# A change to a kernel

A Trainium2 kernel in raw Bass. Each change is traced through the code before it is run; then its result is given, and at the end why.

## The inputs

From the reference program:

~~~python
kernel_name = 'mk_gnn_preln_d1_gnn_r8_fca230'
_drawn_inputs = setup_inputs
def setup_inputs(seed: int=0):
    np.random.seed(seed)
    _w = jnp.asarray
    def _rec_inputs():
        import jax
        import jax.numpy as jnp
        _gk = jax.random.key(seed)
        x = -0.000202 + 1 * jax.random.normal(jax.random.fold_in(_gk, 1), (6250, 64), jnp.float32)
        _s = jax.random.randint(jax.random.fold_in(_gk, 2), (100000,), 0, 6250, jnp.int32)
        _d = jax.random.randint(jax.random.fold_in(_gk, 3), (100000,), 0, 6250, jnp.int32)
        _loop = jnp.arange(6250, dtype=jnp.int32)
        src = jnp.concatenate([_s, _d, _loop])
        dst = jnp.concatenate([_d, _s, _loop])
        _o = jnp.argsort(dst, stable=True)
        src = src[_o]
        dst = dst[_o]
        edge_attr_64 = -5.16925e-05 + 1.00005 * jax.random.normal(jax.random.fold_in(_gk, 11), (206250, 64), jnp.float32)
        return (x, src, dst, edge_attr_64)
    x, src, dst, edge_attr_64 = _rec_inputs()
    def _L0_gnn_setup():
        import jax, jax.numpy as jnp
        import numpy as np
        N_NODES = 12500
        N_EDGES = 200000
        D = 64
        key = jax.random.key(seed)
        ks = jax.random.split(key, 7)
        x = jax.random.normal(ks[0], (N_NODES, D), dtype=jnp.float32)
        edge_index = jax.random.randint(ks[1], (2, N_EDGES), 0, N_NODES, dtype=jnp.int64)
        edge_attr = jax.random.normal(ks[2], (N_EDGES, D), dtype=jnp.float32)
        s = 1.0 / np.sqrt(D)
        W1 = jax.random.normal(ks[3], (D, D), dtype=jnp.float32) * s
        b1 = jnp.zeros((D,), dtype=jnp.float32)
        W2 = jax.random.normal(ks[4], (D, D), dtype=jnp.float32) * s
        b2 = jnp.zeros((D,), dtype=jnp.float32)
        return {'x': x, 'edge_index': edge_index, 'edge_attr': edge_attr, 'W1': W1, 'b1': b1, 'W2': W2, 'b2': b2}
    _L0_gnn_all = _L0_gnn_setup()
    _L0_gnn_in = {k: v for k, v in _L0_gnn_all.items() if k in ('W1', 'b1', 'W2', 'b2')}
    del _L0_gnn_all
    return {'x': x, 'src': src, 'dst': dst, 'edge_attr_64': edge_attr_64, 'L0_gnn_W1': _L0_gnn_in['W1'], 'L0_gnn_b1': _L0_gnn_in['b1'], 'L0_gnn_W2': _L0_gnn_in['W2'], 'L0_gnn_b2': _L0_gnn_in['b2']}
def setup_inputs(seed=0):
    import zlib
    import numpy as np
    out = dict(_drawn_inputs(seed))
    spreads = {'L0_gnn_b1': (0.0, 0.8), 'L0_gnn_b2': (0.0, 0.8)}
    factors = {}
    for name, (base, spread) in spreads.items():
        noise = np.random.default_rng([zlib.crc32(name.encode()), seed]).standard_normal(out[name].shape)
        drawn = base * np.exp(spread * noise) if base else spread * noise
        out[name] = jnp.asarray(drawn.astype(out[name].dtype))
    for name, factor in factors.items():
        out[name] = (out[name] * factor).astype(out[name].dtype)
    return out
~~~

## The kernel

This version passes the check below. Parts that the changes do not touch are left out, as marked.

~~~python
from contextlib import ExitStack
import numpy as np
import concourse.bass as bass
from concourse import mybir
from concourse.alu_op_type import AluOpType as ALU
ACT = mybir.ActivationFunctionType
F32 = mybir.dt.float32
I32 = mybir.dt.int32
U8 = mybir.dt.uint8
AX_X = mybir.AxisListType.X
P = 128
D = 64
EPS = 1e-5
ROW_BYTES = 4 * D
N_NODES = 6250
N_EDGES = 206250
NODES_PER_PART = -(-N_NODES // P)
NODES_PAD = NODES_PER_PART * P
GROUP = 7
N_GROUPS = NODES_PER_PART // GROUP
assert N_GROUPS * GROUP == NODES_PER_PART
TILES_PER_CHUNK = 13
CHUNK = TILES_PER_CHUNK * P
N_CHUNKS = -(-N_EDGES // CHUNK)
EDGES_PAD = N_CHUNKS * CHUNK
SLOTS = 4
PAIR = 2
PAIRS = SLOTS // PAIR
# ... lines 29 to 33 left out
BLOCK = 64
ENDS = 2
SEGMENT_STEPS = 3
# ... lines 37 to 43 stand in the diff
FIRST_PART_TURN = 2
LOOP_PARTS = TURNS - FIRST_PART_TURN
# ... lines 46 to 55 left out
PE_MAX = 4
# ... lines 57 to 60 left out
CAND = GROUP
ROWS_AT = (28, 16)
ROWS_A_LOAD = 16
ROW_TILES = (TURNS - 1) * PAIRS * sum(ROWS_AT) // P
def row_chunk(k):
    half = -(-P * (k + 1) // sum(ROWS_AT)) - 1
    return half // PAIRS + 1, half % PAIRS * PAIR + (k + 1) % PAIR
ROW_CHUNKS = [row_chunk(k) for k in range(ROW_TILES)]
PE_SPARED = ROW_CHUNKS[2::5]
assert (TURNS - 1, SLOTS - 1) not in ROW_CHUNKS and len(set(ROW_CHUNKS)) == ROW_TILES
assert len(PE_SPARED) % PE_MAX == 0
# ... lines 72 to 80 stand in the diff
SCALE = 2048.0
# ... lines 82 to 88 stand in the diff
    return TILES_PER_CHUNK - pe_tiles(t, u) - row_tiles(t, u)
def pe_before(t, u, i=0):
    return sum(pe_tiles(c // SLOTS, c % SLOTS) for c in range(t * SLOTS + u)) + i
def pool_through(t, u):
    return sum(pool_tiles(k, u) for k in range(t + 1))
# ... lines 94 to 97 left out
    before = [turn for turn, slot in ROW_CHUNKS[:k] if slot == u]
    return before[-1] * SLOTS + u if before else None
def cand_bank(t, u, i):
    return pe_before(t, u, i) % CAND_BANKS
def bank_uses_before(t, u, i):
    before = pe_before(t, u, i)
    return before - CAND_BANKS + 1 if before >= CAND_BANKS else None
# ... lines 105 to 111 stand in the diff
    key_table = nc.dram_tensor("key_table", [P, P * PE_MAX], F16, kind="Internal").ap()
    with ExitStack() as ctx:
        def sb(name, shape, dt=F32):
# ... lines 115 to 124 stand in the diff
        part_out = sb("part_out", [2 * D, PART // 2])
# ... lines 126 to 133 stand in the diff
        root_seen = sb("root_seen", [P, 1])
        part_ends_i = sb("part_ends_i", [P, N_CHUNKS], I32)
# ... lines 136 to 140 left out
        eps_col = sb("eps_col", [P, 1])
        iota_i = sb("iota_i", [P, P], I32)
        iota_p = sb("iota_p", [P, 1], I32)
        iota_f = sb("iota_f", [P, P])
        iota_pf = sb("iota_pf", [P, 1])
        ident = sb("ident", [P, P])
# ... lines 147 to 160 left out
        idx_all = sb("idx_all", [P, N_CHUNKS, TILES_PER_CHUNK], I32)
# ... lines 162 to 170 left out
        msg = parts[:, 0, :, :].rearrange("p d r -> p (d r)").rearrange("p (r d) -> p r d", d=D)
        rows_of = parts.rearrange("p k d r -> p k (d r)").rearrange("p k (r d) -> p k r d", d=D)
        ends = [sb(f"ends{u}", [P, ENDS, D]) for u in range(SLOTS)]
        onehot = [sb(f"onehot{u}", [P, ENDS, WIN]) for u in range(SLOTS)]
        src_k = sb("src_k", [P, P * PE_MAX], I32)
# ... lines 176 to 182 stand in the diff
        key_bias = sb("key_bias", [P, KEY_BLOCKS])
        hot_bias = sb("hot_bias", [P, 1])
        table_hi = sb("table_hi", [P, KEY_BLOCKS, D, CAND], F16)
        table_lo = sb("table_lo", [P, KEY_BLOCKS, D, CAND], F16)
        key_pair = [sb(f"key_pair{h}", [P, PAIR, P * PE_MAX], F16) for h in range(PAIRS)]
        key = [key_pair[u // PAIR][:, u % PAIR, :] for u in range(SLOTS)]
        keyhot = [sb(f"keyhot{i}", [P, KEY_BLOCKS, P * PE_MAX], F16) for i in range(2)]
        quot_k = [keyhot[0][:, 2 * i:2 * i + 2, :].rearrange("p a e -> p (a e)").bitcast(F32) for i in range(2)]
# ... lines 191 to 205 left out
        stray_hot = keyhot[0][:, 0:4, :].rearrange("p a e -> p (a e)")[:, 0:2 * TILES_PER_CHUNK * BLOCK].bitcast(F32) \
            .rearrange("p (r w) -> p r w", w=BLOCK)
        ps_edge = ctx.enter_context(nc.psum_tensor("ps_edge", [P, 2 * BANK], F32))
        ps = [ctx.enter_context(nc.psum_tensor(f"ps{i}", [P, BANK], F32)) for i in range(2)] + \
# ... lines 210 to 219 stand in the diff
        part_ends_made = sem("part_ends_made")
        weights_loaded = sem("weights_loaded")
        consts_made = sem("consts_made")
# ... lines 223 to 229 stand in the diff
        summed_sq = sem("summed_sq")
        std_ready = sem("std_ready")
        h_ready = sem("h_ready")
        h_stored = sem("h_stored")
        turned = sem("turned")
        turned_copied = sem("turned_copied")
        outside_ready = sem("outside_ready")
        outside_counted = sem("outside_counted")
# ... lines 238 to 244 stand in the diff
        table_hi_made = sem("table_hi_made")
        table_made = sem("table_made")
        key_loaded = [sem(f"key_loaded{h}") for h in range(PAIRS)]
# ... lines 248 to 251 left out
        first_idx_loaded = sem("first_idx_loaded")
# ... lines 253 to 257 left out
        gathered = [sem(f"gathered{u}") for u in range(SLOTS)]
# ... lines 259 to 264 left out
        key_bias_made = sem("key_bias_made")
        key_distances = sem("key_distances")
# ... lines 267 to 273 stand in the diff
        g_gathered = sem("g_gathered")
        g_summed = sem("g_summed")
# ... lines 276 to 293 left out
        def slot_rows(t, u):
            shift = 1 - row_tiles(t, u)
            return gath_wide[u][:, shift:shift + TILES_PER_CHUNK, :]
        def gather_rows(rows, idx, tiles, signal, released=None):
            for r in range(tiles):
                if released is not None and r in released:
                    nc.gpsimd.wait_ge(cands_ready, released[r])
                nc.gpsimd.indirect_dma_start(
                    out=rows[:, r, :], out_offset=None, in_=h_table,
                    in_offset=bass.IndirectOffsetOnAxis(ap=idx[:, r:r + 1], axis=0),
                ).then_inc(signal, 16)
        def first(t):
            return isinstance(t, int) and t == 0
# ... lines 307 to 317 left out
        def scatter_ends(u, bank, signal):
            for k in range(ENDS):
                last = nc.tensor.matmul(bank[k * D:(k + 1) * D, :], ends[u][:, k, :], onehot[u][:, k, :],
                                        start=True, stop=True)
            last.then_inc(signal, 1)
        def scatter_strays(bank, signal):
            for r in range(TILES_PER_CHUNK):
                half = slice(r % 2 * D, r % 2 * D + D)
                last = nc.tensor.matmul(bank[half, 0:BLOCK], msg[:, r, :], stray_hot[:, r, :], start=(r < 2),
                                        stop=(r >= TILES_PER_CHUNK - 2))
# ... lines 328 to 337 stand in the diff
            layer_of(agg[:, MARGIN + nodes:MARGIN + nodes + n], n, out, done)
        def layer_of(nodes, n, out, done):
            for half in range(2):
                last = nc.tensor.matmul(out[half * D:(half + 1) * D, :], w1_sb[:, :],
                                        nodes[:, half * (n // 2):(half + 1) * (n // 2)], start=True, stop=True)
            last.then_inc(done, 1)
        def first_relu(out, bank, ready):
            nc.scalar.activation(out, bank, ACT.Relu, bias=b1_sb[:, 0:1]).then_inc(ready, 1)
        def second_layer(z1, out, done):
            for half in range(2):
                rows = slice(half * D, (half + 1) * D)
                last = nc.tensor.matmul(out[rows, :], w2_sb[rows, :], z1[rows, :], start=True, stop=True)
            last.then_inc(done, 1)
        def add_residual(out, x, bank, ready):
            nc.vector.scalar_tensor_tensor(out=out, in0=bank, scalar=b2_sb[:, 0:1], in1=x, op0=ALU.add,
                                           op1=ALU.add).then_inc(ready, 1)
# ... lines 354 to 357 left out
        def end_bank(part, layer):
            start, stop = END_PARTS[part - LOOP_PARTS]
            return ps_cand[2 * (part - LOOP_PARTS) + layer][:, 0:(stop - start) // 2]
        def first_end_layer(part, done):
            first_layer(END_PARTS[part - LOOP_PARTS][0], END_PARTS[part - LOOP_PARTS][1] - END_PARTS[part - LOOP_PARTS][0],
                        end_bank(part, 0), done)
# ... lines 364 to 373 stand in the diff
            for g in range(N_GROUPS):
                sp.wait_ge(h_ready, g + 1)
                sp.dma_start(h_store[:, g, :], h_a[:, group_rows(g), :].rearrange("p b d -> p (b d)")
                             ).then_inc(h_stored, 16)
            sp.wait_ge(keys_made, 1)
            sp.dma_start(key_table, key_h[:, :]).then_inc(keys_stored, 16)
            sp.wait_ge(keys_stored, 16)
            for h in range(1, PAIRS):
                sp.dma_start(key_pair[h][:, :, :].rearrange("p c e -> p (c e)"),
                             key_table[h * PAIR:(h + 1) * PAIR].rearrange("c e -> (c e)").partition_broadcast(P)
                             ).then_inc(key_loaded[h], 16)
# ... lines 385 to 448 left out
            with sp.If(flag > 0):
                with sp.Fori(0, N_CHUNKS) as c:
# ... lines 451 to 453 left out
                    sp.dma_start(edge_pair[0][:, 0:1, :, :], edges_t[:, bass.ds(c, 1), :, :]).then_inc(g_edge_loaded, 16)
                sp.wait_ge(out_stored, 16 * N_PARTS)
                with sp.Fori(0, LOOP_PARTS) as k:
                    sp.dma_start(part_x[:, :], x_t[:, bass.ds(k * (PART // 2), PART // 2)]).then_inc(again_loaded, 16)
                    sp.wait_ge(again_out, k + 1)
                    sp.sem_inc(store_begun, 1)
                    sp.dma_start(out[:, bass.ds(k * (PART // 2), PART // 2)], part_out[:, :]).then_inc(again_stored, 16)
                    sp.wait_ge(again_stored, k * 16 + 16)
                    sp.sem_inc(store_begun, 1)
# ... lines 463 to 467 left out
        def _(pool):
            nc.gpsimd.iota(iota_i[:, :], [[1, P]], base=0, channel_multiplier=0).then_inc(iota_made, 1)
            nc.gpsimd.iota(iota_p[:, :], [[0, 1]], base=0, channel_multiplier=1).then_inc(iota_made, 1)
            nc.gpsimd.iota(key_iota_i[:, :], [[P, KEY_BLOCKS]], base=0, channel_multiplier=1).then_inc(iota_made, 1)
            part_ends = part_ends_i[:, :].rearrange("p (t u) -> p t u", u=SLOTS)
            nc.gpsimd.iota(part_ends[:, :, 0:1], [[PART, TURNS], [0, 1]], base=-PART, channel_multiplier=0
# ... lines 474 to 497 stand in the diff
                pool.wait_ge(summed, t * SLOTS + (u + 1))
                n, m, k = pool_tiles(t, u), pe_tiles(t, u), row_tiles(t, u)
                released = {i * n // m: pe_before(t, u, i) + 1 for i in range(m)}
                if not alone(t, u):
                    gather_rows(slot_rows(t, u)[:, k:, :], idx_all[:, t * SLOTS + u, k:], n, gathered[u], released)
                    return
                early = n - END_LATE
                gather_rows(slot_rows(t, u)[:, m:, :], idx_all[:, t * SLOTS + u, m:], early, gathered[u],
                            {r: count for r, count in released.items() if r < early})
                gather_rows(slot_rows(t, u)[:, END_EARLY:, :], idx_all[:, t * SLOTS + u, END_EARLY:], END_LATE, gathered_late,
# ... lines 508 to 517 stand in the diff
                with pool.Fori(0, N_CHUNKS) as c:
                    pool.wait_ge(g_free, c + 1)
                    pool.wait_ge(g_idx_loaded, c * 16 + 16)
                    pool.sem_inc(slot_taken, 1)
                    gather_rows(gath[0], idx_again, TILES_PER_CHUNK, g_gathered)
# ... lines 523 to 560 stand in the diff
                                     ACT.Copy, scale=SCALE).then_inc(table_hi_made, 1)
                if g == KEYS_BEHIND:
                    spread_keys()
            def zero_odd_half():
                act.wait_ge(ident_made, 1)
                nc.scalar.activation(agg[D:2 * D, :], iota_f[D:2 * D, 0:1].to_broadcast([D, AGG_COLS]), ACT.Copy,
                                     scale=0.0).then_inc(odd_half_zeroed, 1)
            agg_rows = agg[0:D, MARGIN:MARGIN + NODES_PAD].rearrange("d (a p b) -> d a b p", a=N_GROUPS, b=GROUP)
            def copy_turned(g):
                for k, n in enumerate(TURN_ROWS):
                    b = sum(TURN_ROWS[:k])
                    act.wait_ge(turned, g * len(TURN_ROWS) + k + 1)
                    nc.scalar.activation(agg_rows[:, g, b:b + n, :],
                                         ps[turn_bank(g, k)][0:D, 0:n * P].rearrange("d (b p) -> d b p", p=P),
                                         ACT.Copy).then_inc(turned_copied, 1)
            def copy_edges(t, u):
                if u % PAIR == 0 or first(t):
                    act.wait_ge(edge_loaded[u // PAIR], t * 16 + 16)
                nc.scalar.activation(edge_near, edge[u], ACT.Copy).then_inc(edge_copied, 1)
            def key_differences(t, u):
                n = pe_tiles(t, u) * P
                if u % PAIR == 0 or first(t):
                    act.wait_ge(key_loaded[u // PAIR], t * 16 + 16)
                if u >= 2 or not first(t):
                    act.wait_ge(cands_ready, pe_before(*back(t, u, 1)) + CANDS_FREE)
                for a in range(KEY_BLOCKS):
                    last = nc.scalar.activation(keyhot[u % 2][:, a, 0:n], key[u][:, P * PE_MAX - n:], ACT.Abs,
                                                bias=key_bias[:, a:a + 1])
# ... lines 589 to 595 stand in the diff
                key_differences(t, u)
                key_hots(t, u)
# ... lines 598 to 615 stand in the diff
            act.wait_ge(weights_loaded, 16 * WEIGHT_LOADS)
# ... lines 617 to 643 left out
        def _(dve):
            steps = [0]
            def then(ins):
                steps[0] += 1
                ins.then_inc(dve_step, 1)
                dve.wait_ge(dve_step, steps[0])
            nc.vector.memset(ones_col[:, :], 1.0)
            nc.vector.memset(hot_bias[:, :], 1.0 / SCALE)
            nc.vector.memset(eps_col[:, :], EPS).then_inc(consts_made, 1)
            dve.wait_ge(iota_made, 3)
            nc.vector.tensor_copy(key_iota[:, :], key_iota_i[:, :])
            nc.vector.tensor_scalar(key_bias[:, :], key_iota_i[:, :], -1.0, None, ALU.mult).then_inc(key_bias_made, 1)
            nc.vector.tensor_copy(iota_pf[:, :], iota_p[:, :])
# ... lines 657 to 666 stand in the diff
                return nc.vector.tensor_scalar(out, steps_of[1], -ROUND, None, ALU.add)
# ... lines 668 to 680 stand in the diff
                                        ALU.add).then_inc(summed_sq, 1)
            def inverse(half, groups):
                j = slice(groups[0] * GROUP, (groups[-1] + 1) * GROUP)
                dve.wait_ge(std_ready, half + 1)
# ... lines 685 to 695 stand in the diff
                square_sums(g)
            for g in range(N_GROUPS - FIRST_HALF - 1, FIRST_HALF):
                scaled(g)
            inverse(1, range(FIRST_HALF, N_GROUPS))
# ... lines 700 to 737 left out
            def outside_edges():
# ... lines 739 to 750 left out
                then(nc.vector.scalar_tensor_tensor(out=outside_1[:, :], in0=least_room[:, :],
                                                    scalar=0.0, in1=outside_0[:, :],
                                                    op0=ALU.is_lt, op1=ALU.max))
                nc.vector.scalar_tensor_tensor(out=outside[:, :], in0=last_base[:, :],
# ... lines 755 to 761 stand in the diff
            def mask_candidates(t, u, i):
                c = t * SLOTS + u
                mask = cand_mask[:, bass.ds(c * PE_MAX + (PE_MAX - pe_tiles(t, u) + i), 1), :]
                dve.wait_ge(cands_ready, pe_before(t, u, i) + (1 + CANDS_FREE))
                nc.vector.tensor_tensor(picked[i][:, :, :],
                                        ps_cand[cand_bank(t, u, i)][:, 0:D * CAND].rearrange("p (d b) -> p d b", b=CAND),
                                        mask.to_broadcast([P, D, CAND]), ALU.mult).then_inc(masked, 1)
            def add_candidates(t, u, i):
                column = i if alone(t, u) else TILES_PER_CHUNK - pe_tiles(t, u) + i
                dve.wait_ge(masked, pe_before(t, u, i) + 1)
                nc.vector.tensor_reduce(slot_rows(t, u)[:, column, :], picked[i][:, :, :], AX_X, ALU.add).then_inc(selected, 1)
# ... lines 773 to 805 left out
            def part_edges(t, u):
                dve.wait_ge(summed, t * SLOTS + (u + 1 + SLOTS))
                for k in range(ENDS):
                    last = nc.vector.scalar_tensor_tensor(
# ... lines 810 to 836 left out
            def end_products(c, cols, summed_through):
# ... lines 838 to 842 left out
                for k in range(ENDS):
                    last = nc.vector.scalar_tensor_tensor(
# ... lines 845 to 847 left out
                last.then_inc(parted, 1)
            def window_base(t, u):
                return dve.value_load(base_i[0:1, bass.ds(t * SLOTS + u, 1)], min_val=0, max_val=N_NODES - 1)
            def accumulate(t, u, base=None, scattered_through=0, behind=False):
# ... lines 852 to 857 left out
                nc.vector.tensor_tensor(agg[:, window], agg[:, window],
                                        scatter_window(t, u), ALU.add).then_inc(accumulated, 1)
            def chunk(t, u, since=2, between=None, late=(6, 5)):
                if u == 0:
                    candidate_masks(t)
                if u % 2:
                    for n in late:
# ... lines 865 to 887 stand in the diff
                    window_places(FAR_CHUNKS)
# ... lines 889 to 928 left out
            with dve.If(flag > 0):
# ... lines 930 to 947 left out
                with dve.Fori(0, N_CHUNKS) as c:
# ... lines 949 to 956 left out
                    with dve.Fori(0, N_BLOCKS) as b:
                        done = c * N_BLOCKS + b
                        dve.wait_ge(g_step, done + c + 8)
                        nc.vector.tensor_tensor(stray_hot, iota_grid(BLOCK),
                                                stray_rel[:, :].unsqueeze(2).to_broadcast([P, TILES_PER_CHUNK, BLOCK]),
                                                ALU.is_equal).then_inc(g_onehot, 1)
                        dve.wait_ge(g_onehot, done + 1)
                        nc.vector.tensor_scalar(stray_rel[:, :], stray_rel[:, :], -float(BLOCK), None,
                                                ALU.add).then_inc(g_step, 1)
                        dve.wait_ge(g_scattered, done + 1)
                        block = bass.ds(b * BLOCK + MARGIN, BLOCK)
                        nc.vector.tensor_tensor(agg[:, block], agg[:, block], ps[0][:, 0:BLOCK], ALU.add).then_inc(g_accumulated, 1)
                        dve.wait_ge(g_accumulated, done + 1)
                with dve.Fori(0, LOOP_PARTS) as k:
                    nc.vector.tensor_copy(again_nodes, agg[:, bass.ds(k * PART + MARGIN, PART)]).then_inc(again_copied, 1)
# ... lines 972 to 976 left out
                dve.wait_ge(again_layer2, LAST + 1)
# ... lines 978 to 986 stand in the diff
                    for i in range(n):
                        last = nc.tensor.transpose(ps[turn_bank(g, k)][0:D, i * P:(i + 1) * P],
                                                   h_a[:, g * GROUP + sum(TURN_ROWS[:k]) + i, :], ident[:, :])
                    last.then_inc(turned, 1)
            def first_candidates():
# ... lines 992 to 1001 stand in the diff
                        if a == KEY_BLOCKS - 1:
                            last.then_inc(cands_ready, 1)
            def candidates(t, u):
                c = t * SLOTS + u
                pe.wait_ge(act_hots, c + 1)
                for i in range(pe_tiles(t, u)):
                    bank = ps_cand[cand_bank(t, u, i)]
# ... lines 1009 to 1011 left out
                    for a in range(KEY_BLOCKS):
                        for half in (table_hi, table_lo):
                            last = nc.tensor.matmul(bank[:, 0:D * CAND], keyhot[u % 2][:, a, i * P:(i + 1) * P],
# ... lines 1015 to 1017 left out
                    last.then_inc(cands_ready, 1)
            def scatter_rows(c, cols, done):
                u = c % SLOTS
                bank = scatter_window(c // SLOTS, u)
                pe.wait_ge(parted, done)
                for r in range(cols.start, cols.stop):
                    for k in range(ENDS):
                        last = nc.tensor.matmul(bank[k * D:(k + 1) * D, :], rows_of[:, k, r, :], onehot[u][:, k, :],
                                                start=(r == 0), stop=(r == TILES_PER_CHUNK - 1))
                if cols.stop == TILES_PER_CHUNK:
                    last.then_inc(scattered, 1)
            def scatter_chunk(t, u):
                c = t * SLOTS + u
                if u % PAIR:
# ... lines 1032 to 1058 stand in the diff
                scatter_chunk(*back(t, u, 2))
                if (t, u) == (TURNS - 1, PAIR):
                    candidates(t, u + 1)
                if layer and u < PAIR:
# ... lines 1063 to 1071 left out
            pe.wait_ge(masked, pe_before(TURNS - 1, SLOTS - 1, 1))
            first_end_layer(PENULT, layer1_done)
            pe.wait_ge(z1_ready, PENULT + 1)
            pe.wait_ge(masked, pe_before(TURNS - 1, SLOTS - 1, 2))
# ... lines 1076 to 1090 left out
            with pe.If(flag > 0):
# ... lines 1092 to 1098 left out
                with pe.Fori(0, LOOP_PARTS) as k:
# ... lines 1100 to 1105 left out
                    pe.sem_inc(second_begun, 1)
# ... lines 1107 to 1110 left out
def kernel(x, src, dst, edge_attr_64, L0_gnn_W1, L0_gnn_b1, L0_gnn_W2, L0_gnn_b2):
# ... lines 1112 to 1114 left out
    x_pad = np.zeros((NODES_PAD, D), x.dtype)
# ... lines 1116 to 1119 left out
    src_pe = np.concatenate([src_pe[:-1, :, -PE_MAX:], src_pe[-1:, :, :PE_MAX]]).transpose(0, 2, 1)
    src_keys = np.zeros((P, PE_MAX * P), np.int32)
    src_keys[:N_CHUNKS] = src_pe.reshape(N_CHUNKS, PE_MAX * P)
    src_rows = np.stack([src.reshape(N_CHUNKS, P, TILES_PER_CHUNK)[t * SLOTS + u, :, 0] for t, u in ROW_CHUNKS])
# ... lines 1124 to 1131 stand in the diff
        "src_keys": src_keys,
        "src_cands": src_pe.transpose(2, 0, 1),
        "dst_t": dst.reshape(N_CHUNKS, P, TILES_PER_CHUNK).transpose(1, 0, 2),
        "base_t": dst[::CHUNK],
# ... lines 1136 to 1151 left out
~~~

## The check

Each version is built for the chip and then run in the instruction-level simulator with its race detector on. The run must end, and the outputs must be finite and agree with the reference within bounds. A version can fail by a data race, a semaphore race, a deadlock, NaN or inf, wrong values, a read of memory that it has not written, or a refusal by the build. The simulator fills memory that was never written with NaN and refuses most reads of bytes that still belong to an earlier tile.

## Change 1, to the kernel above

~~~diff
--- before.py
+++ after.py
@@ -37,7 +37,7 @@
 N_BLOCKS = NODES_PAD // BLOCK
 BANK = 512
 TURN_ROWS = (4, GROUP - 4)
-TURNS_BESIDE = ((0, 1, 2, 3), (4, 5), (6,), ())
+TURNS_BESIDE = ((0, 1), (2, 3), (4, 5), (6,))
 FIRST_HALF = 4
 NEAR_CHUNKS, FAR_CHUNKS = slice(0, 3 * SLOTS), slice(3 * SLOTS, N_CHUNKS)
 PART = 192
@@ -72,9 +72,8 @@
 KEY_BLOCKS = N_GROUPS
 KEYS_BEHIND = 1
 POOL_LOW = 3
-WARM_ROWS = (P, P - 1, P // 2)
-FIRST_NEAR = 1
-NEAR_GROUPS = sum(len(g) for g in TURNS_BESIDE[:FIRST_NEAR + 1])
+NEAR_GROUPS = sum(len(g) for g in TURNS_BESIDE[:3])
+PAIRED = -(-GROUP // 2)
 CAND_BANKS = 4
 F16 = mybir.dt.float16
 BF16 = mybir.dt.bfloat16
@@ -82,7 +81,7 @@
 assert D ** 0.5 * SCALE < 65504
 ROUND = 1.5 * 2.0 ** 23
 def pe_tiles(t, u):
-    return PE_MAX - int((t, u) in PE_SPARED)
+    return PE_MAX - int((t, u) in PE_SPARED) if (t, u) != (0, 0) else 0
 def row_tiles(t, u):
     return int((t, u) in ROW_CHUNKS)
 def pool_tiles(t, u):
@@ -105,7 +104,9 @@
 def row_share(t, h, edges):
     begin = ((t - 1) * PAIRS + h) * sum(ROWS_AT) + (ROWS_AT[0] if edges else 0)
     return range(begin, min(begin + ROWS_AT[edges], P * ROW_TILES))
-def build(nc, x_rows, x_t, src_t, src_rows, src_keys, src_cands, dst_t, base_t, edges_t, w1, b1, w2, b2, out):
+def x_piece(g):
+    return slice(g * PAIRED * P, (g + 1) * PAIRED * P)
+def build(nc, x_nodes, x_cols, x_t, src_t, src_rows, src_keys, src_cands, dst_t, base_t, edges_t, w1, b1, w2, b2, out):
     h_table = nc.dram_tensor("h_table", [NODES_PAD, D], F32, kind="Internal").ap()
     h_bytes = h_table.rearrange("n d -> (n d)").bitcast(U8)
     h_store = h_table.rearrange("(a p b) d -> p a (b d)", a=N_GROUPS, p=P)
@@ -115,10 +116,10 @@
             return ctx.enter_context(nc.sbuf_tensor(name, shape, dt))
         def sem(name):
             return ctx.enter_context(nc.semaphore(name))
-        xh = sb("xh", [P, 2 * NODES_PER_PART, D])
-        x_a = xh[:, 0:NODES_PER_PART, :]
-        h_a = xh[:, NODES_PER_PART:, :]
-        edge_sum = x_a.rearrange("p j d -> p (j d)")[:, 0:TILES_PER_CHUNK * D].rearrange("p (r d) -> p r d", d=D)
+        x_c = sb("x_c", [2 * D, N_GROUPS * PAIRED * P])
+        h_a = sb("h_a", [P, NODES_PER_PART, D])
+        centring = sb("centring", [2 * D, 2 * D])
+        edge_sum = x_c[:, 0:TILES_PER_CHUNK * D].rearrange("p (r d) -> p r d", d=D)
         x_sq = sb("x_sq", [P, NODES_PER_PART, D])
         part_x = sb("part_x", [2 * D, PART // 2])
         part_z1 = sb("part_z1", [2 * D, PART // 2])
@@ -126,8 +127,11 @@
         end_x = sb("end_x", [2 * D, END_COLS // 2])
         end_z1 = sb("end_z1", [2 * D, END_COLS // 2])
         end_out = sb("end_out", [2 * D, END_COLS // 2])
-        row_sum = sb("row_sum", [P, NODES_PER_PART])
-        row_mean = sb("row_mean", [P, NODES_PER_PART])
+        near_sum = sb("near_sum", [P, TILES_PER_CHUNK])
+        near_mean = sb("near_mean", [P, TILES_PER_CHUNK])
+        near_ssq = sb("near_ssq", [P, TILES_PER_CHUNK])
+        near_std = sb("near_std", [P, TILES_PER_CHUNK])
+        near_rstd = sb("near_rstd", [P, TILES_PER_CHUNK])
         row_ssq = sb("row_ssq", [P, NODES_PER_PART])
         row_std = sb("row_std", [P, NODES_PER_PART])
         row_rstd = sb("row_rstd", [P, NODES_PER_PART])
@@ -176,7 +180,6 @@
         key_h = sb("key_h", [P, P * PE_MAX], F16)
         row_pick = sb("row_pick", [P, PAIR, P], F16)
         src_c = sb("src_c", [P, N_CHUNKS, PE_MAX], I32)
-        warm = sb("warm", [P, len(WARM_ROWS), D])
         cand_mask = sb("cand_mask", [P, N_CHUNKS * PE_MAX, CAND])
         key_iota_i = sb("key_iota_i", [P, KEY_BLOCKS], I32)
         key_iota = sb("key_iota", [P, KEY_BLOCKS])
@@ -210,10 +213,17 @@
             [ps_edge[:, i * BANK:(i + 1) * BANK] for i in range(2)]
         edge_near = ps_edge[:, 0:TILES_PER_CHUNK * D].rearrange("p (r d) -> p r d", d=D)
         ps_cand = [ctx.enter_context(nc.psum_tensor(f"ps_cand{i}", [P, BANK], F32)) for i in range(CAND_BANKS)]
+        wide_bank = ps_cand[:CAND_BANKS - 1] + ps
+        group_bank = [bank[:, 0:GROUP * D].rearrange("p (b d) -> p b d", d=D) for bank in wide_bank]
+        keys_bank = ps_cand[CAND_BANKS - 1]
         x_loaded = [sem(f"x_loaded{g}") for g in range(N_GROUPS)]
         meta_loaded = sem("meta_loaded")
         keys_loaded = sem("keys_loaded")
-        dve_sums = sem("dve_sums")
+        near_centred = sem("near_centred")
+        near_squared = sem("near_squared")
+        near_summed = sem("near_summed")
+        near_std_ready = sem("near_std_ready")
+        centring_made = sem("centring_made")
         part_loaded = sem("part_loaded")
         second_begun = sem("second_begun")
         store_begun = sem("store_begun")
@@ -223,7 +233,6 @@
         iota_made = sem("iota_made")
         odd_half_zeroed = sem("odd_half_zeroed")
         ident_made = sem("ident_made")
-        mean_ready = sem("mean_ready")
         dve_step = sem("dve_step")
         centred = sem("centred")
         squared = sem("squared")
@@ -238,7 +247,6 @@
         flag_ready = sem("flag_ready")
         keys_made = sem("keys_made")
         keys_stored = sem("keys_stored")
-        key_step = sem("key_step")
         row_picked = sem("row_picked")
         masks_made = sem("masks_made")
         keys_spread = sem("keys_spread")
@@ -267,7 +275,6 @@
         act_hots = sem("act_hots")
         scattered = sem("scattered")
         accumulated = sem("accumulated")
-        warmed = sem("warmed")
         g_free = sem("g_free")
         g_idx_loaded = sem("g_idx_loaded")
         g_edge_loaded = sem("g_edge_loaded")
@@ -328,10 +335,6 @@
             last.then_inc(signal, 1)
         def turn_bank(g, k):
             return g % 2 * len(TURN_ROWS) + k
-        def centre(engine, g):
-            return engine.tensor_tensor(x_a[:, group_rows(g), :], x_a[:, group_rows(g), :],
-                                        row_mean[:, group_rows(g)].unsqueeze(2).to_broadcast([P, GROUP, D]),
-                                        ALU.subtract)
         def group_rows(g):
             return slice(g * GROUP, (g + 1) * GROUP)
         def first_layer(nodes, n, out, done):
@@ -364,10 +367,11 @@
         block = ctx.enter_context(nc.Block())
         @block.sync
         def _(sp):
-            for g in range(1, N_GROUPS, 2):
-                sp.dma_start(x_a[:, group_rows(g), :], x_rows[:, g, :, :]).then_inc(x_loaded[g], 16)
+            sp.dma_start(x_c[:, x_piece(1)], x_cols[:, x_piece(1)]).then_inc(x_loaded[1], 16)
+            sp.dma_start(idx_all[:, 0:SLOTS, :], src_t[:, 0:SLOTS, :]).then_inc(first_idx_loaded, 16)
+            for g in range(3, N_GROUPS, 2):
+                sp.dma_start(x_c[:, x_piece(g)], x_cols[:, x_piece(g)]).then_inc(x_loaded[g], 16)
             sp.dma_start(src_k[:, :], src_keys).then_inc(keys_loaded, 16)
-            sp.dma_start(idx_all[:, 0:SLOTS, :], src_t[:, 0:SLOTS, :]).then_inc(first_idx_loaded, 16)
             for h in range(PAIRS):
                 sp.dma_start(edge_pair[h][:, :, :, :], edges_t[:, h * PAIR:(h + 1) * PAIR, :, :]
                              ).then_inc(edge_loaded[h], 16)
@@ -474,24 +478,12 @@
                            ).then_inc(part_ends_made, 1)
             nc.gpsimd.iota(part_ends[:, :, 1:SLOTS], [[PART, TURNS], [0, SLOTS - 1]], base=0, channel_multiplier=0
                            ).then_inc(part_ends_made, 1)
-            for g in range(N_GROUPS):
-                pool.wait_ge(mean_ready, g + 1)
-                centre(nc.gpsimd, g).then_inc(centred, 1)
-            pool.wait_ge(keys_loaded, 16)
-            nc.gpsimd.tensor_scalar(quot_k[0], src_k[:, :], 1.0 / CAND, -(CAND // 2) / CAND, ALU.mult,
-                                    ALU.add).then_inc(key_step, 1)
-            pool.wait_ge(key_step, 1)
-            nc.gpsimd.tensor_scalar(quot_k[1], quot_k[0], ROUND, None, ALU.add).then_inc(key_step, 1)
-            pool.wait_ge(key_step, 2)
-            nc.gpsimd.tensor_scalar(key_h[:, :], quot_k[1], -ROUND, None, ALU.add).then_inc(keys_made, 1)
-            pool.wait_ge(iota_made, 3)
-            for i, n in enumerate(WARM_ROWS):
-                nc.gpsimd.indirect_dma_start(
-                    out=warm[0:n, i, :], out_offset=None, in_=x_rows.rearrange("p a b d -> (p a b) d"),
-                    in_offset=bass.IndirectOffsetOnAxis(ap=iota_p[0:n, 0:1], axis=0),
-                ).then_inc(warmed, 16)
-            pool.wait_ge(first_idx_loaded, 16)
-            pool.wait_ge(h_stored, 16 * N_GROUPS)
+            def gather_first():
+                for r in range(TILES_PER_CHUNK):
+                    nc.gpsimd.indirect_dma_start(
+                        out=slot_rows(0, 0)[:, r, :], out_offset=None, in_=x_nodes,
+                        in_offset=bass.IndirectOffsetOnAxis(ap=idx_all[:, 0, r:r + 1], axis=0),
+                    ).then_inc(gathered[0], 16)
             def gather_chunk(t, u):
                 if (t, u) == (1, 0):
                     pool.wait_ge(late_idx_loaded, 16)
@@ -508,10 +500,13 @@
                             {r - early: count for r, count in released.items() if r >= early})
             pool.sem_inc(summed, SLOTS)
             pool.sem_inc(cands_ready, CANDS_FREE)
+            pool.wait_ge(first_idx_loaded, 16)
+            gather_first()
+            pool.wait_ge(h_stored, 16 * N_GROUPS)
             for t in range(TURNS):
                 for u in range(SLOTS):
-                    gather_chunk(t, u)
-            pool.wait_ge(warmed, 16 * len(WARM_ROWS))
+                    if (t, u) != (0, 0):
+                        gather_chunk(t, u)
             pool.wait_ge(flag_ready, 1)
             flag = pool.value_load(outside_i[0:1, 0:1], min_val=0, max_val=P)
             with pool.If(flag > 0):
@@ -523,38 +518,30 @@
         @block.scalar
         def _(act):
             for g in range(0, N_GROUPS, 2):
-                act.dma_start(x_a[:, group_rows(g), :], x_rows[:, g, :, :]).then_inc(x_loaded[g], 16)
+                act.dma_start(x_c[:, x_piece(g)], x_cols[:, x_piece(g)]).then_inc(x_loaded[g], 16)
             act.dma_start(dst_i[:, :, :], dst_t).then_inc(meta_loaded, 16)
             act.dma_start(base_i[:, :], base_t.partition_broadcast(P)).then_inc(meta_loaded, 16)
             act.dma_start(src_c[:, :, :], src_cands).then_inc(meta_loaded, 16)
             act.wait_ge(consts_made, 1)
             nc.scalar.activation(root_seen[:, :], eps_col[:, :], ACT.Sqrt)
-            def mean(g):
-                act.wait_ge(dve_sums, g + 1)
-                nc.scalar.activation(row_mean[:, group_rows(g)], row_sum[:, group_rows(g)], ACT.Copy,
-                                     scale=1.0 / D).then_inc(mean_ready, 1)
             def square(g):
                 act.wait_ge(centred, g + 1)
-                nc.scalar.activation(x_sq[:, group_rows(g), :], x_a[:, group_rows(g), :], ACT.Square
+                nc.scalar.activation(x_sq[:, group_rows(g), :], group_bank[g], ACT.Square
                                      ).then_inc(squared, 1)
             def deviation(groups):
                 j = slice(groups[0] * GROUP, (groups[-1] + 1) * GROUP)
                 act.wait_ge(summed_sq, groups[-1] + 1)
                 nc.scalar.activation(row_std[:, j], row_ssq[:, j], ACT.Sqrt, bias=eps_col[:, 0:1],
                                      scale=1.0 / D).then_inc(std_ready, 1)
-            for g in range(N_GROUPS):
-                mean(g)
-                if g >= 2:
-                    square(g - 2)
+            for g in range(FIRST_HALF + 1):
+                square(g)
             deviation(range(FIRST_HALF))
-            for g in range(N_GROUPS - 2, N_GROUPS):
+            for g in range(FIRST_HALF + 1, N_GROUPS):
                 square(g)
             deviation(range(FIRST_HALF, N_GROUPS))
             def spread_keys():
-                for u in range(PAIR):
-                    act.wait_ge(keys_spread, u + 1)
-                    nc.scalar.activation(key[u], ps_cand[CAND_BANKS - 1 - u][:, 0:P * PE_MAX], ACT.Copy
-                                         ).then_inc(key_loaded[0], 16 // PAIR)
+                act.wait_ge(keys_spread, 1)
+                nc.scalar.activation(key[1], keys_bank[:, 0:P * PE_MAX], ACT.Copy).then_inc(key_loaded[0], 16)
             for g in range(N_GROUPS):
                 act.wait_ge(h_ready, g + 1)
                 nc.scalar.activation(table_hi[:, g, :, :], h_a[:, group_rows(g), :].rearrange("p b d -> p d b"),
@@ -589,7 +576,7 @@
                 last.then_inc(key_distances, 1)
             def key_hots(t, u):
                 n = pe_tiles(t, u) * P
-                act.wait_ge(key_distances, t * SLOTS + u)
+                act.wait_ge(key_distances, t * SLOTS + u - 1)
                 nc.scalar.activation(keyhot[u % 2][:, :, 0:n], keyhot[u % 2][:, :, 0:n], ACT.Relu,
                                      bias=hot_bias[:, 0:1], scale=-1.0 / SCALE).then_inc(act_hots, 1)
             def compare_keys(t, u):
@@ -598,18 +585,32 @@
             def copy_next(t, u):
                 act.wait_ge(parted, t * SLOTS + u)
                 copy_edges(t, u)
-            act.sem_inc(act_hots, 1)
+            def near_square():
+                act.wait_ge(near_centred, 1)
+                nc.scalar.activation(msg, slot_rows(0, 0), ACT.Square).then_inc(near_squared, 1)
+            def near_deviation():
+                act.wait_ge(near_summed, 1)
+                nc.scalar.activation(near_std[:, :], near_ssq[:, :], ACT.Sqrt, bias=eps_col[:, 0:1], scale=1.0 / D
+                                     ).then_inc(near_std_ready, 1)
+            act.sem_inc(act_hots, 2)
             act.wait_ge(key_bias_made, 1)
-            for u in range(SLOTS - 1):
-                compare_keys(0, u + 1)
-                for g in TURNS_BESIDE[u]:
-                    copy_turned(g)
-                if u == FIRST_NEAR:
-                    act.wait_ge(turned_copied, NEAR_GROUPS * len(TURN_ROWS))
-                    copy_edges(0, 1)
+            for g in TURNS_BESIDE[0]:
+                copy_turned(g)
+            compare_keys(0, 2)
+            near_square()
+            near_deviation()
+            for g in TURNS_BESIDE[1]:
+                copy_turned(g)
+            compare_keys(0, 3)
+            for g in TURNS_BESIDE[2]:
+                copy_turned(g)
+            act.wait_ge(turned_copied, NEAR_GROUPS * len(TURN_ROWS))
+            copy_edges(0, 1)
+            compare_keys(1, 0)
+            for g in TURNS_BESIDE[3]:
+                copy_turned(g)
             copy_next(0, 2)
             zero_odd_half()
-            compare_keys(1, 0)
             for u in range(1, SLOTS):
                 copy_next(*back(1, u, 2))
                 compare_keys(1, u)
@@ -657,10 +658,13 @@
             then(nc.vector.tensor_copy(iota_f[:, :], iota_i[:, :]))
             nc.vector.tensor_scalar(ident[:, :], iota_f[:, :], iota_pf[:, 0:1], None,
                                     ALU.is_equal).then_inc(ident_made, 1)
-            for u in range(PAIR):
-                last = nc.vector.tensor_scalar(row_pick[:, u, :], iota_pf[:, 0:1].to_broadcast([P, P]), float(u), None,
-                                               ALU.is_equal)
-            last.then_inc(row_picked, 1)
+            dve.wait_ge(ident_made, 1)
+            for half in (slice(0, D), slice(D, 2 * D)):
+                nc.vector.memset(centring[half, D - half.start:2 * D - half.start], 0.0).then_inc(centring_made, 1)
+                nc.vector.tensor_scalar(centring[half, half], ident[half, half], -1.0 / D, None, ALU.add
+                                        ).then_inc(centring_made, 1)
+            nc.vector.tensor_scalar(row_pick[:, 1, :], iota_pf[:, 0:1].to_broadcast([P, P]), 1.0, None, ALU.is_equal
+                                    ).then_inc(row_picked, 1)
             def quotient(out, steps_of, n):
                 then(nc.vector.tensor_scalar(steps_of[0], n, 1.0 / CAND, -(CAND // 2) / CAND, ALU.mult, ALU.add))
                 then(nc.vector.tensor_scalar(steps_of[1], steps_of[0], ROUND, None, ALU.add))
@@ -668,13 +672,9 @@
             def compare_first_keys():
                 dve.wait_ge(key_loaded[0], 16)
                 for a in range(KEY_BLOCKS):
-                    last = nc.vector.tensor_scalar(keyhot[0][:, a, :], key[0], key_iota[:, a:a + 1], 1.0 / SCALE,
+                    last = nc.vector.tensor_scalar(keyhot[1][:, a, :], key[1], key_iota[:, a:a + 1], 1.0 / SCALE,
                                                    ALU.is_equal, ALU.mult)
                 last.then_inc(keyhot_ready, 1)
-            for g in range(N_GROUPS):
-                dve.wait_ge(x_loaded[g], 16)
-                nc.vector.tensor_reduce(row_sum[:, group_rows(g)], x_a[:, group_rows(g), :], AX_X,
-                                        ALU.add).then_inc(dve_sums, 1)
             def square_sums(g):
                 dve.wait_ge(squared, g + 1)
                 nc.vector.tensor_reduce(row_ssq[:, group_rows(g)], x_sq[:, group_rows(g), :], AX_X,
@@ -685,11 +685,13 @@
                 then(nc.vector.reciprocal(row_rstd[:, j], row_std[:, j]))
             def scaled(g):
                 nc.vector.scalar_tensor_tensor(
-                    out=h_a[:, group_rows(g), :], in0=x_a[:, group_rows(g), :], scalar=0.0,
+                    out=h_a[:, group_rows(g), :], in0=group_bank[g], scalar=0.0,
                     in1=row_rstd[:, group_rows(g)].unsqueeze(2).to_broadcast([P, GROUP, D]),
                     op0=ALU.max, op1=ALU.mult).then_inc(h_ready, 1)
             for g in range(FIRST_HALF + 1):
                 square_sums(g)
+            dve.wait_ge(keys_loaded, 16)
+            quotient(key_h[:, :], quot_k, src_k[:, :]).then_inc(keys_made, 1)
             inverse(0, range(FIRST_HALF))
             for g in range(FIRST_HALF + 1, N_GROUPS):
                 scaled(g - FIRST_HALF - 1)
@@ -755,7 +757,7 @@
                                                scalar=float(LAST_NODES + MARGIN), in1=outside_1[:, :],
                                                op0=ALU.is_lt, op1=ALU.max).then_inc(outside_ready, 1)
             def begin_picks(t, u):
-                if u > 0 or not first(t):
+                if pe_before(t, u):
                     dve.wait_ge(selected, pe_before(t, u))
                 if u == 0:
                     dve.wait_ge(masks_made, t + 1)
@@ -865,23 +867,44 @@
                         accumulate(*back(t, u, n), scattered_through=n - late[-1], behind=True)
                 if since >= 1:
                     combine(*back(t, u, 1), between, back(t, u, 2) if since >= 2 else None)
+            def near_centre():
+                dve.wait_ge(gathered[0], 16 * TILES_PER_CHUNK)
+                then(nc.vector.tensor_reduce(near_sum[:, :], slot_rows(0, 0), AX_X, ALU.add))
+                then(nc.vector.tensor_scalar(near_mean[:, :], near_sum[:, :], 1.0 / D, None, ALU.mult))
+                nc.vector.tensor_tensor(slot_rows(0, 0), slot_rows(0, 0),
+                                        near_mean[:, :].unsqueeze(2).to_broadcast([P, TILES_PER_CHUNK, D]),
+                                        ALU.subtract).then_inc(near_centred, 1)
+            def near_square_sums():
+                dve.wait_ge(near_squared, 1)
+                nc.vector.tensor_reduce(near_ssq[:, :], msg, AX_X, ALU.add).then_inc(near_summed, 1)
+            def near_scaled():
+                dve.wait_ge(near_std_ready, 1)
+                then(nc.vector.reciprocal(near_rstd[:, :], near_std[:, :]))
+                then(nc.vector.scalar_tensor_tensor(
+                    out=slot_rows(0, 0), in0=slot_rows(0, 0), scalar=0.0,
+                    in1=near_rstd[:, :].unsqueeze(2).to_broadcast([P, TILES_PER_CHUNK, D]), op0=ALU.max, op1=ALU.mult))
+            near_centre()
             dve.wait_ge(row_idx_loaded, 16)
             nc.vector.tensor_scalar(row_at[:, :], row_idx[:, :], float(ROW_BYTES), None, ALU.mult).then_inc(row_at_made, 1)
             dve.wait_ge(meta_loaded, 16 * 3)
             candidate_numbers()
             candidate_masks(0)
+            near_square_sums()
             for k in range(ENDS):
                 sides(NEAR_CHUNKS, k)
             window_places(NEAR_CHUNKS)
+            near_scaled()
             combine(0, 0)
             chunk(0, 2, late=())
             chunk(0, 3, late=())
+            chunk(1, 0)
             dve.wait_ge(odd_half_zeroed, 1)
             nc.vector.memset(agg[0:D, 0:MARGIN], 0.0)
             dve.wait_ge(turned_copied, N_GROUPS * len(TURN_ROWS))
             nc.vector.memset(agg[0:D, MARGIN + NODES_PAD:], 0.0).then_inc(accumulated, 1)
             for u in range(SLOTS):
-                chunk(1, u, late=(5,) if u == 1 else (6, 5))
+                if u > 0:
+                    chunk(1, u, late=(5,) if u == 1 else (6, 5))
                 if u < ENDS:
                     sides(FAR_CHUNKS, u)
                 if u == ENDS:
@@ -978,9 +1001,15 @@
                 add_residual(end_out[:, end_cols(LAST)], end_x[:, end_cols(LAST)], end_bank(LAST, 1), again_out)
         @block.tensor
         def _(pe):
+            def centre_group(g):
+                pe.wait_ge(x_loaded[g], 16)
+                for k in range(PAIRED):
+                    col = g * PAIRED + k
+                    last = nc.tensor.matmul(wide_bank[g][:, k * 2 * D:(k + 1) * 2 * D], x_c[:, col * P:(col + 1) * P],
+                                            centring[:, :], start=True, stop=True)
+                last.then_inc(centred, 1)
             def turn_h(g):
-                pe.wait_ge(ident_made, 1)
-                pe.wait_ge(h_ready, g + 1)
+                pe.wait_ge(h_ready, N_GROUPS)
                 for k, n in enumerate(TURN_ROWS):
                     if g >= 2:
                         pe.wait_ge(turned_copied, (g - 2) * len(TURN_ROWS) + k + 1)
@@ -992,10 +1021,10 @@
                 pe.wait_ge(keyhot_ready, 1)
                 for a in range(KEY_BLOCKS):
                     pe.wait_ge(table_made, a + 1)
-                    for i in range(pe_tiles(0, 0)):
+                    for i in range(pe_tiles(0, 1)):
                         for half in (table_hi, table_lo):
-                            last = nc.tensor.matmul(ps_cand[cand_bank(0, 0, i)][:, 0:D * CAND],
-                                                    keyhot[0][:, a, i * P:(i + 1) * P],
+                            last = nc.tensor.matmul(ps_cand[cand_bank(0, 1, i)][:, 0:D * CAND],
+                                                    keyhot[1][:, a, i * P:(i + 1) * P],
                                                     half[:, a, :, :].rearrange("p d b -> p (d b)"),
                                                     start=(a == 0 and half is table_hi),
                                                     stop=(a == KEY_BLOCKS - 1 and half is table_lo))
@@ -1032,27 +1061,32 @@
                     pe.wait_ge(accumulated, c + 1)
                 pe.wait_ge(ends_ready, c + 1)
                 scatter_ends(u, scatter_window(t, u), scattered)
-            for g in TURNS_BESIDE[0][:2]:
-                turn_h(g)
+            pe.wait_ge(centring_made, 4)
+            for g in range(N_GROUPS):
+                centre_group(g)
             pe.wait_ge(row_picked, 1)
             pe.wait_ge(keys_made, 1)
-            for u in range(PAIR):
-                nc.tensor.matmul(ps_cand[CAND_BANKS - 1 - u][:, 0:P * PE_MAX], row_pick[:, u, :], key_h[:, :],
-                                 start=True, stop=True).then_inc(keys_spread, 1)
+            nc.tensor.matmul(keys_bank[:, 0:P * PE_MAX], row_pick[:, 1, :], key_h[:, :], start=True, stop=True
+                             ).then_inc(keys_spread, 1)
+            for g in TURNS_BESIDE[0]:
+                turn_h(g)
             first_candidates()
-            for g in TURNS_BESIDE[0][2:]:
+            for g in TURNS_BESIDE[1]:
                 turn_h(g)
-            for u in range(1, SLOTS):
+            for u in range(2, SLOTS):
                 candidates(0, u)
                 for g in TURNS_BESIDE[u]:
                     turn_h(g)
-            pe.wait_ge(turned_copied, N_GROUPS * len(TURN_ROWS))
-            scatter_chunk(0, 0)
+            def first_scatter():
+                pe.wait_ge(turned_copied, N_GROUPS * len(TURN_ROWS))
+                scatter_chunk(0, 0)
             def pair(t, u, layer):
                 candidates(t, u)
                 if layer and u >= PAIR:
                     pe.wait_ge(z1_ready, t - (FIRST_PART_TURN - 1))
                     second_layer(part_z1[:, :], part_bank[1], layer2_done)
+                if (t, u) == (1, 0):
+                    first_scatter()
                 if (t, u) != (TURNS - 1, PAIR):
                     candidates(t, u + 1)
                 scatter_chunk(*back(t, u, 3))
@@ -1124,8 +1158,12 @@
     dst = np.concatenate([np.asarray(dst), np.asarray(dst)[N_EDGES - 1:].repeat(extra)])
     edges = np.full((EDGES_PAD, D), -1e30, np.float32)
     edges[:N_EDGES] = np.asarray(edge_attr_64)
+    x_cols = np.zeros((N_GROUPS, P, 2 * PAIRED, D), x.dtype)
+    x_cols[:, :, :GROUP] = x_pad.reshape(N_GROUPS, P, GROUP, D)
+    x_cols = x_cols.reshape(N_GROUPS, P, PAIRED, 2 * D).transpose(3, 0, 2, 1).reshape(2 * D, N_GROUPS * PAIRED * P)
     arrays = {
-        "x_rows": x_pad.reshape(N_GROUPS, P, GROUP, D).transpose(1, 0, 2, 3),
+        "x_nodes": x_pad,
+        "x_cols": x_cols,
         "x_t": np.concatenate([x_pad.T[:, s:e].reshape(D, 2, -1).transpose(1, 0, 2).reshape(2 * D, -1) for s, e in PARTS], 1),
         "src_t": src.reshape(N_CHUNKS, P, TILES_PER_CHUNK).transpose(1, 0, 2),
         "src_rows": src_rows,
~~~

### Trace

1. Hunks in order.
 - `TURNS_BESIDE` becomes (0,1),(2,3),(4,5),(6). `WARM_ROWS` and `FIRST_NEAR` go. `NEAR_GROUPS` = 6, `PAIRED` = 4.
 - `pe_tiles(0,0)` = 0, which shifts `pe_before` and `pool_tiles`.
 - `x_rows` gives way to `x_nodes` and `x_cols`.
 - SBUF: `xh` becomes `x_c`, `h_a` and `centring`; `near_*` appear; `row_sum`, `row_mean` and `warm` go.
 - PSUM: `wide_bank` (7 banks) and `keys_bank` = `ps_cand[3]`. Semaphores `near_*` and `centring_made` replace others.
 - SP and ACT loads go to `x_c`.
 - Pool loses the centring, keys and warm-up, and gains `gather_first`.
 - ACT: `square` reads PSUM, `spread_keys` copies only `key[1]`, `act_hots` starts at 2, and the order of copies and compares changes.
 - DVE: centring matrix, key quotient, `near_*` steps; `chunk(1, 0)` moves before the memsets.
 - PE: `centre_group`, one key matmul, first candidates for chunk 1, first scatter inside `pair(1,0)`.
 - Host: `x_nodes`, `x_cols`.

2. Centring layout. Host `x_cols` is `[2D, g, k, p]`, so column (4g+k)*128+p holds features of node rows b = 2k and 2k+1 of partition p. The matmul gives out[p, j] = sum over f of x_c[f, p]*centring[f, j], written at columns k*128 onward. That is b = 2k + j//64 and d = j%64, as `group_bank` reads it. For k = 3 the last 64 columns come from zero padding and 448..511 are not read. Is the matrix right? For half (0,64) the memset covers columns 64:128; for half (64,128) it covers 0:64. The diagonal blocks are ident - 1/64. It subtracts the mean, and all four quarters are written before `pe.wait_ge(centring_made, 4)` passes (2 increments per half).

3. Bank count. `ps_edge` 2, `ps0`, `ps1` and four `ps_cand` make 8 banks. Groups 0..6 take ps_cand 0..2, ps0, ps1 and the two ps_edge banks; keys take ps_cand3. Each matmul has start=True and stop=True on disjoint columns; clearing bits does not clear data by the Trainium skill's page on PSUM, so earlier columns stay.

4. Can two engines meet in one of these banks? `square(g)` waits `centred` ≥ g+1, incremented by the last matmul of the bank. `scaled(g)` reads the bank after `std_ready`. For groups 0..3 that follows ACT squares 0..4; while DVE does `scaled(0)`, ACT does squares 5 and 6 in other banks. `scaled(4..6)` follows `std_ready` ≥ 2, after all squares. PE next writes ps banks in `turn_h(0)` after `h_ready` ≥ 7, so every `scaled` is complete. ps_cand 0..2 are written in `first_candidates`, after that same wait. No overlap.

5. `keys_bank`. PE writes it after `row_picked` and `keys_made`; ACT reads it after `keys_spread` ≥ 1. `first_candidates` writes `cand_bank(0,1,3)` = 3, the same bank. It waits `keyhot_ready`, which follows DVE's `key_loaded[0]` ≥ 16, which follows ACT's copy. Ordered. `row_pick[:,1,:]` is 1 on partition 1, so chunk 1's keys are spread. `key[0]` is unwritten for turn 0; do any printed lines read it? `compare_first_keys` reads `key[1]`, and `compare_keys` begins at (0,2). The first ACT reader of `key[0]` is `compare_keys(1,0)`, which waits `key_loaded[0]` ≥ 32. The lines where SP releases that reload are left out.

6. `quot_k` aliases `keyhot[0]`, now written by DVE. ACT writes `keyhot[0]` in `compare_keys(0,2)`, whose `cands_ready` wait is only 0 + CANDS_FREE, already met. Is there another order? ACT has passed `keys_spread`; PE had waited `keys_made`, the increment of the last quotient step. Closed. DVE's `compare_first_keys` now writes `keyhot[1]`, and ACT's first write to it is (0,3), waiting 4 + CANDS_FREE, after `first_candidates`.

7. Counts. ACT compares are (0,2),(0,3),(1,0),...: `key_distances` is 1 after (0,2), and the wait is 2-1 = 1. At (1,0) it is 3 and the wait 4+0-1 = 3. A middle one, (5,2): 20+2-1 = 21, and (5,2) is the 21st compare. `act_hots`: 2 at the start, 3 after (0,2), and `candidates(0,2)` waits 3. At (1,0) it waits 5 and gets 5. `pe_before(0,2)` = 4 and `pe_before(1,0)` = 12. The total falls by 4, so bank indices modulo 4 at the tail are unchanged.

8. Chunk 0 gather. `pool_tiles(0,0)` = 13 and `gather_first` adds 13*16 = 208, which `near_centre` waits for and which equals 16*`pool_through(0,0)`. Columns 0..12 of `idx_all[:,0]` lie inside the first load, awaited through `first_idx_loaded`. `x_nodes` is in natural node order and `h_table` "(a p b)" is too. Indices stay below 6250 of 6272 rows. The later loop skips (0,0), so nothing doubles.

9. Near layer norm. The sum and mean go through `then`, then an in-place subtraction, `near_centred`. ACT squares into `msg`; DVE waits `near_squared`, reduces, `near_summed`; ACT takes sqrt(ssq/64 + eps) and DVE waits `near_std_ready`. The reciprocal and max-times-rstd go through `then`. The Trainium skill's VectorE page says a same-engine read after write needs a semaphore; each such pair has one. `part_edges(0,0)` writes `msg` only after the reduce, confirmed through ACT's wait. Could `candidate_numbers` or `candidate_masks(0)` use scratch that overlaps `parts` while ACT fills `msg`? Their buffers are left out, so this stays unseen.

10. Turn order against ACT. PE: turns 0,1; first candidates; 2,3; candidates(0,2); 4,5; candidates(0,3); 6. ACT: copies 0,1; compare(0,2); near steps; copies 2,3; compare(0,3); copies 4,5; edges; compare(1,0); copy 6. `turn_h(2)` needs copies of group 0, done before the near steps. `candidates(0,2)` needs `masked` 1..4 from DVE's picks of (0,1), and those need `first_candidates`, DVE's near steps and input loads. The near steps need ACT past compare(0,2), which waits for nothing from PE. No cycle.

11. `edge_near` covers ps[2] and ps[3], which odd groups use. `turned_copied` ≥ 12 covers groups 0..5, and group 6 uses ps[0], ps[1]. Clear. compare(1,0) waits 8 + CANDS_FREE, so candidates(0,2) is finished with `keyhot[0]`.

12. Moved `chunk(1,0)`. It makes masks for turn 1 and combines (0,3), which needs `copy_next(0,2)`. ACT reaches that after `compare_keys(1,0)` and the copies of group 6; neither needs DVE's later memsets. On PE, `candidates(1,0)` needs `masked` 9..12, picks of (0,3). Then `first_scatter` waits 14 turned copies, and `scatter_chunk(0,0)` comes before `candidates(1,1)`. DVE's `chunk(1,1)` accumulates (0,0), needing just that scatter. `scatter_chunk(0,1)` waits `accumulated` ≥ 2: the memset and (0,0). It closes, with the turned copies finished before agg is added to.

13. `begin_picks`: for (0,0) and (0,1) `pe_before` is 0 and the wait drops out. The `masks_made` wait sits in (0,0)'s call. How `combine` handles zero candidates is left out.

14. Space. 25088 B become 14336 + 12544; centring adds 512 and near buffers 260; 768 + 392 go. Growth is 1404 B; the total cannot be formed. Operands: ACT and DVE read PSUM as fp32, one PSUM tensor each; Pool touches only SBUF and DRAM. Legal. `edge_sum` in `x_c` is written after every centring matmul is done, through `centred`, the squares and `summed_sq`.

15. Weighing. No printed line gives a fault. The riskiest new access is ACT's write of `keyhot[0]` at (0,2) over DVE's quotient scratch, closed by `act.wait_ge(keys_spread, 1)` behind `pe.wait_ge(keys_made, 1)`. What remains is unseen: the SP key reload release, the scratch aliases and `combine` with no candidates. The forecast is a pass.

Verdict before the run: it passes the check (chance of passing: 77 in 100).

### Result

The version passed the check. It also gave the right result on a Trainium2 chip.

## Why change 1 passed

A near version failed with a data race:

~~~text
PsumBankConflict: PSUM bank conflict (core 0): PE WRITE(ps_cand0) and the earlier PE WRITE(ps_cand0) both use PSUM bank 4, partitions 0-31, and nothing orders them: the earlier instruction is PE instruction #1 and engine PE is only synchronized with PE instructions through #0. PSUM collision: two Tensor Engine matmuls from different row tiles (stationary operands at SBUF partitions 0 and 64, tiling mode 64x128) write the same PSUM bank quadrant (partitions 0-127 and 0-127) without ordering. The PE array runs different row tiles of one tiling mode concurrently; on trn2 this is NRT error 1004 (PSUM_COLLISION) at 4 or more fp32 columns per matmul and silently wrong sums at 1-2 columns.
[cut]
~~~

From that version to this one (the hunks that bear on the fault; 4 others are left out):

~~~diff
--- before.py
+++ after.py
@@ -117,7 +117,7 @@
         def sem(name):
             return ctx.enter_context(nc.semaphore(name))
-        x_c = sb("x_c", [2 * D, X_COLS * P])
+        x_c = sb("x_c", [2 * D, N_GROUPS * PAIRED * P])
         h_a = sb("h_a", [P, NODES_PER_PART, D])
-        centring = sb("centring", [2 * D, D])
+        centring = sb("centring", [2 * D, 2 * D])
         edge_sum = x_c[:, 0:TILES_PER_CHUNK * D].rearrange("p (r d) -> p r d", d=D)
         x_sq = sb("x_sq", [P, NODES_PER_PART, D])
@@ -659,6 +660,8 @@
                                     ALU.is_equal).then_inc(ident_made, 1)
             dve.wait_ge(ident_made, 1)
-            nc.vector.scalar_tensor_tensor(out=centring[:, :], in0=ident[:, 0:D], scalar=-1.0 / D, in1=ident[:, D:2 * D],
-                                           op0=ALU.add, op1=ALU.add).then_inc(centring_made, 1)
+            for half in (slice(0, D), slice(D, 2 * D)):
+                nc.vector.memset(centring[half, D - half.start:2 * D - half.start], 0.0).then_inc(centring_made, 1)
+                nc.vector.tensor_scalar(centring[half, half], ident[half, half], -1.0 / D, None, ALU.add
+                                        ).then_inc(centring_made, 1)
             nc.vector.tensor_scalar(row_pick[:, 1, :], iota_pf[:, 0:1].to_broadcast([P, P]), 1.0, None, ALU.is_equal
                                     ).then_inc(row_picked, 1)
@@ -1001,8 +1004,8 @@
             def centre_group(g):
                 pe.wait_ge(x_loaded[g], 16)
-                for b in range(GROUP):
-                    col, half = (g * GROUP + b) // 2, (g * GROUP + b) % 2 * D
-                    last = nc.tensor.matmul(group_bank[g][:, b, :], x_c[half:half + D, col * P:(col + 1) * P],
-                                            centring[half:half + D, :], start=True, stop=True)
+                for k in range(PAIRED):
+                    col = g * PAIRED + k
+                    last = nc.tensor.matmul(wide_bank[g][:, k * 2 * D:(k + 1) * 2 * D], x_c[:, col * P:(col + 1) * P],
+                                            centring[:, :], start=True, stop=True)
                 last.then_inc(centred, 1)
             def turn_h(g):
@@ -1156,8 +1159,7 @@
     edges = np.full((EDGES_PAD, D), -1e30, np.float32)
     edges[:N_EDGES] = np.asarray(edge_attr_64)
-    x_cols = np.zeros((2, D, X_COLS, P), x.dtype)
-    by_column = x_pad.reshape(N_GROUPS, P, GROUP, D).transpose(3, 0, 2, 1).reshape(D, NODES_PER_PART, P)
-    x_cols[0], x_cols[1, :, :NODES_PER_PART // 2] = by_column[:, 0::2], by_column[:, 1::2]
-    x_cols = x_cols.reshape(2 * D, X_COLS * P)
+    x_cols = np.zeros((N_GROUPS, P, 2 * PAIRED, D), x.dtype)
+    x_cols[:, :, :GROUP] = x_pad.reshape(N_GROUPS, P, GROUP, D)
+    x_cols = x_cols.reshape(N_GROUPS, P, PAIRED, 2 * D).transpose(3, 0, 2, 1).reshape(2 * D, N_GROUPS * PAIRED * P)
     arrays = {
         "x_nodes": x_pad,
~~~

The place most likely to break is the centring product, where seven node rows share one PSUM bank. Here `centre_group` issues `PAIRED` = 4 matmuls per group. Each takes `x_c[:, col * P:(col + 1) * P]` over all 128 partitions against `centring[:, :]`. Every matmul therefore uses the full row range, and no two row tiles exist to run side by side. The off-diagonal memsets to 0.0 keep the two packed rows apart, `-1.0 / D` is added only in the diagonal blocks, and `pe.wait_ge(centring_made, 4)` covers all four writes.

The near version cut the operands at `half = (g * GROUP + b) % 2 * D`, so consecutive matmuls had stationary operands at partitions 0 and 64. Both wrote columns of `group_bank[g]`, one bank, on partitions 0-127. The message names exactly that: PE #1 and a later PE write of `ps_cand0`, bank 4, stationary operands at partitions 0 and 64, tiling mode 64x128. Disjoint columns did not help.

The deciding rule is in the message, and the Trainium skill's PSUM page agrees: different row tiles may not write one bank at the same time, and software must order them. This version also gave the right result on a chip.

The trace in hindsight. The forecast was right. Step 2 came nearest to the deciding fact: it worked out the block-diagonal product and its 128-partition packing. Steps 2 and 3 never asked whether matmuls sharing a bank use different row tiles; step 3 settled only disjoint columns and cleared bits, which would not have told this version from the near one. Recounts hold: 4 centring increments, `pe_before(1,0)` = 12, 208 for the gather, growth of 1404 B. Steps 5, 9, 13 and 14 left open the key reload release, scratch aliases, `combine` with no candidates and the space total. Step 10 (picks of (0,1)) and step 12 (picks of (0,3)) also lean on left-out lines. The pass settles these doubts for the checker, and the chip run gave the right result.

To carry over. When a change puts several matmuls into one PSUM bank, compare the start partitions and row extents of their SBUF operands: different row tiles of one tiling mode that write the same PSUM bank quadrant need ordering even with disjoint columns, while a zero-padded full-height operand avoids the tiles altogether.
